# Deeper pipelining of the sorted expert blocks, with a new PSUM bank layout for logits, ranks and expert outputs and an earlier wait on the zero fills

A Trainium2 kernel in raw Bass, reviewed for correctness before it was run.

## The reference

~~~python
import numpy as np
import jax
import jax.numpy as jnp
def _softmax(x, axis=-1):
    return jax.nn.softmax(x, axis=axis)
def _gelu(x):
    return jax.nn.gelu(x, approximate=True)
def _silu(x):
    return jax.nn.silu(x)
def _sigmoid(x):
    return jax.nn.sigmoid(x)
def _layernorm(x, axis=-1, eps=1e-05):
    m = jnp.mean(x, axis=axis, keepdims=True)
    v = jnp.var(x, axis=axis, keepdims=True)
    return (x - m) / jnp.sqrt(v + eps)
def _scatter_add(tgt, idx, src, axis=0):
    return tgt.at[idx].add(src)
def _segment_sum(src, seg, n):
    return jax.ops.segment_sum(src, seg, n)
kernel_name = 'mk_decoder_postln_d1_seqx_r4_e0d5b6'
def setup_inputs(seed: int=0):
    np.random.seed(seed)
    _w = jnp.asarray
    def _rec_inputs():
        import jax
        import jax.numpy as jnp
        _rk = jax.random.key(seed)
        x = 7.22e-05 + 1 * jax.random.normal(jax.random.fold_in(_rk, 1), (2, 1024, 256), jnp.float32)
        _lenS = 1024 - jax.random.randint(jax.random.fold_in(_rk, 7), (2,), 0, max(1, 1024 // 4) + 1, jnp.int32)
        _lenS2 = 77 - jax.random.randint(jax.random.fold_in(_rk, 8), (2,), 0, max(1, 77 // 4) + 1, jnp.int32)
        _ctx_1024P = jax.random.normal(jax.random.fold_in(_rk, 11), (2, 16, 256), jnp.float32)
        _ctx_1024c = jax.random.dirichlet(jax.random.fold_in(_rk, 511), 0.3 * jnp.ones((16,), jnp.float32), (2, 77))
        _ctx_1024t = jnp.einsum('bsk,bkd->bsd', _ctx_1024c, _ctx_1024P)
        _ctx_1024t = _ctx_1024t * jax.lax.rsqrt(jnp.mean(jnp.square(_ctx_1024t)) + 1e-12) * 0.953939
        ctx_1024 = 4.13588e-05 + 0.999923 * (_ctx_1024t + 0.3 * jax.random.normal(jax.random.fold_in(_rk, 611), (2, 77, 256), jnp.float32))
        _validS = jnp.arange(1024)[None, :] < _lenS[:, None]
        _validS2 = jnp.arange(77)[None, :] < _lenS2[:, None]
        _causal = jnp.tril(jnp.ones((1024, 1024), dtype=bool))
        mask_BxSxS2_ik1 = jnp.where(jnp.broadcast_to(_validS2[:, None, :], (2, 1024, 77)), 1, 0).astype(jnp.int32)
        return (x, ctx_1024, mask_BxSxS2_ik1)
    x, ctx_1024, mask_BxSxS2_ik1 = _rec_inputs()
    def _L0_attn_setup():
        import jax, jax.numpy as jnp
        import numpy as np
        NUM_HEADS = 16
        key = jax.random.key(seed)
        kx, kq, kk, kv = jax.random.split(key, 4)
        N, S, D = (2, 1024, 256)
        scale = 1.0 / np.sqrt(D)
        x = jax.random.normal(kx, (N, S, D), dtype=jnp.float32)
        Wq = jax.random.normal(kq, (D, D), dtype=jnp.float32) * scale
        Wk = jax.random.normal(kk, (D, D), dtype=jnp.float32) * scale
        Wv = jax.random.normal(kv, (D, D), dtype=jnp.float32) * scale
        return {'x': x, 'Wq': Wq, 'Wk': Wk, 'Wv': Wv}
    _L0_attn_all = _L0_attn_setup()
    _L0_attn_in = {k: v for k, v in _L0_attn_all.items() if k in ('Wq', 'Wk', 'Wv')}
    del _L0_attn_all
    def _L0_xattn_setup():
        import jax, jax.numpy as jnp
        import numpy as np
        HID = 256
        HEADS = 16
        HEAD_DIM = HID // HEADS
        def _split_heads(x, W, b):
            B, S, _ = x.shape
            y = x @ W + b
            return y.reshape(B, S, HEADS, HEAD_DIM).transpose(0, 2, 1, 3)
        key = jax.random.key(seed)
        ks = jax.random.split(key, 12)
        B, S = (4, 512)
        inp = {'query': jax.random.normal(ks[0], (B, S, HID), dtype=jnp.float32), 'key': jax.random.normal(ks[1], (B, S, HID), dtype=jnp.float32), 'value': jax.random.normal(ks[2], (B, S, HID), dtype=jnp.float32), 'mask': jax.random.randint(ks[3], (B, S, S), 0, 2, dtype=jnp.int32), 'Wq': jax.random.normal(ks[4], (HID, HID), dtype=jnp.float32) * (1.0 / np.sqrt(HID)), 'bq': jnp.zeros((HID,), dtype=jnp.float32), 'Wk': jax.random.normal(ks[5], (HID, HID), dtype=jnp.float32) * (1.0 / np.sqrt(HID)), 'bk': jnp.zeros((HID,), dtype=jnp.float32), 'Wv': jax.random.normal(ks[6], (HID, HID), dtype=jnp.float32) * (1.0 / np.sqrt(HID)), 'bv': jnp.zeros((HID,), dtype=jnp.float32), 'Wo': jax.random.normal(ks[7], (HID, HID), dtype=jnp.float32) * (1.0 / np.sqrt(HID)), 'bo': jnp.zeros((HID,), dtype=jnp.float32)}
        return inp
    _L0_xattn_all = _L0_xattn_setup()
    _L0_xattn_in = {k: v for k, v in _L0_xattn_all.items() if k in ('Wq', 'bq', 'Wk', 'bk', 'Wv', 'bv', 'Wo', 'bo')}
    del _L0_xattn_all
    def _L0_ffn_setup():
        import jax, jax.numpy as jnp
        import numpy as np
        D_MODEL = 256
        N_EXPERTS = 8
        TOP_K = 2
        LN_EPS = 1e-05
        key = jax.random.key(seed)
        ks = jax.random.split(key, 8)
        B, S, d, E = (2, 512, D_MODEL, N_EXPERTS)
        f = 2 * d
        s_in = 0.02
        return {'x': jax.random.normal(ks[0], (B, S, d), jnp.float32), 'Wg': jax.random.normal(ks[1], (d, E), jnp.float32) * s_in, 'bg': jnp.zeros((E,), jnp.float32), 'W1': jax.random.normal(ks[2], (E, d, f), jnp.float32) * s_in, 'b1': jnp.zeros((E, f), jnp.float32), 'W2': jax.random.normal(ks[3], (E, f, d), jnp.float32) * s_in, 'b2': jnp.zeros((E, d), jnp.float32), 'gamma': jnp.ones((d,), jnp.float32), 'beta': jnp.zeros((d,), jnp.float32)}
    _L0_ffn_all = _L0_ffn_setup()
    _L0_ffn_in = {k: v for k, v in _L0_ffn_all.items() if k in ('Wg', 'bg', 'W1', 'b1', 'W2', 'b2', 'gamma', 'beta')}
    del _L0_ffn_all
    return {'x': x, 'ctx_1024': ctx_1024, 'mask_BxSxS2_ik1': mask_BxSxS2_ik1, 'L0_attn_Wq': _L0_attn_in['Wq'], 'L0_attn_Wk': _L0_attn_in['Wk'], 'L0_attn_Wv': _L0_attn_in['Wv'], 'L0_xattn_Wq': _L0_xattn_in['Wq'], 'L0_xattn_bq': _L0_xattn_in['bq'], 'L0_xattn_Wk': _L0_xattn_in['Wk'], 'L0_xattn_bk': _L0_xattn_in['bk'], 'L0_xattn_Wv': _L0_xattn_in['Wv'], 'L0_xattn_bv': _L0_xattn_in['bv'], 'L0_xattn_Wo': _L0_xattn_in['Wo'], 'L0_xattn_bo': _L0_xattn_in['bo'], 'L0_ffn_Wg': _L0_ffn_in['Wg'], 'L0_ffn_bg': _L0_ffn_in['bg'], 'L0_ffn_W1': _L0_ffn_in['W1'], 'L0_ffn_b1': _L0_ffn_in['b1'], 'L0_ffn_W2': _L0_ffn_in['W2'], 'L0_ffn_b2': _L0_ffn_in['b2'], 'L0_ffn_gamma': _L0_ffn_in['gamma'], 'L0_ffn_beta': _L0_ffn_in['beta']}
def reference(x, ctx_1024, mask_BxSxS2_ik1, L0_attn_Wq, L0_attn_Wk, L0_attn_Wv, L0_xattn_Wq, L0_xattn_bq, L0_xattn_Wk, L0_xattn_bk, L0_xattn_Wv, L0_xattn_bv, L0_xattn_Wo, L0_xattn_bo, L0_ffn_Wg, L0_ffn_bg, L0_ffn_W1, L0_ffn_b1, L0_ffn_W2, L0_ffn_b2, L0_ffn_gamma, L0_ffn_beta):
    import jax
    import jax.numpy as jnp
    def _L0_attn_ref(x, Wq, Wk, Wv):
        import jax, jax.numpy as jnp
        import numpy as np
        NUM_HEADS = 16
        N, S, D = x.shape
        H = NUM_HEADS
        hd = D // H
        q = (x @ Wq.T).reshape(N, S, H, hd).transpose(0, 2, 1, 3)
        k = (x @ Wk.T).reshape(N, S, H, hd).transpose(0, 2, 1, 3)
        v = (x @ Wv.T).reshape(N, S, H, hd).transpose(0, 2, 1, 3)
        energy = jnp.einsum('nhqd,nhkd->nhqk', q, k)
        attn = jax.nn.softmax(energy / jnp.sqrt(jnp.float32(hd)), axis=3)
        out = jnp.einsum('nhql,nhld->nhqd', attn, v)
        return out.transpose(0, 2, 1, 3).reshape(N, S, D)
    def _L0_xattn_ref(query, key, value, mask, Wq, bq, Wk, bk, Wv, bv, Wo, bo):
        import jax, jax.numpy as jnp
        import numpy as np
        HID = 256
        HEADS = 16
        HEAD_DIM = HID // HEADS
        def _split_heads(x, W, b):
            B, S, _ = x.shape
            y = x @ W + b
            return y.reshape(B, S, HEADS, HEAD_DIM).transpose(0, 2, 1, 3)
        B, S, _ = query.shape
        Q = _split_heads(query, Wq, bq)
        K = _split_heads(key, Wk, bk)
        V = _split_heads(value, Wv, bv)
        scale = 1.0 / jnp.sqrt(jnp.asarray(HEAD_DIM, dtype=Q.dtype))
        energy = jnp.einsum('bhqd,bhkd->bhqk', Q, K) * scale
        m = mask[:, None, :, :]
        energy = jnp.where(m == 0, jnp.asarray(-1000000000.0, dtype=energy.dtype), energy)
        attn = jax.nn.softmax(energy, axis=-1)
        out = jnp.einsum('bhqk,bhkd->bhqd', attn, V)
        out = out.transpose(0, 2, 1, 3).reshape(B, S, HID)
        return out @ Wo + bo
    def _L0_ffn_ref(x, Wg, bg, W1, b1, W2, b2, gamma, beta):
        import jax, jax.numpy as jnp
        import numpy as np
        D_MODEL = 256
        N_EXPERTS = 8
        TOP_K = 2
        LN_EPS = 1e-05
        logits = jnp.einsum('bsd,de->bse', x, Wg) + bg
        topk_vals, topk_idx = jax.lax.top_k(logits, TOP_K)
        topk_w = jax.nn.softmax(topk_vals, axis=-1)
        h = jax.nn.relu(jnp.einsum('bsd,edf->bsef', x, W1) + b1)
        eo = jnp.einsum('bsef,efd->bsed', h, W2) + b2
        sel = jnp.take_along_axis(eo, topk_idx[..., None], axis=2)
        mixed = jnp.sum(sel * topk_w[..., None], axis=2)
        y = mixed + x
        mu = jnp.mean(y, axis=-1, keepdims=True)
        var = jnp.mean(jnp.square(y - mu), axis=-1, keepdims=True)
        return gamma * (y - mu) * jax.lax.rsqrt(var + LN_EPS) + beta
    x = _layernorm(x + _L0_attn_ref(x, L0_attn_Wq, L0_attn_Wk, L0_attn_Wv), axis=-1)
    x = _layernorm(x + _L0_xattn_ref(x, ctx_1024, ctx_1024, mask_BxSxS2_ik1, L0_xattn_Wq, L0_xattn_bq, L0_xattn_Wk, L0_xattn_bk, L0_xattn_Wv, L0_xattn_bv, L0_xattn_Wo, L0_xattn_bo), axis=-1)
    x = _layernorm(x + _L0_ffn_ref(x, L0_ffn_Wg, L0_ffn_bg, L0_ffn_W1, L0_ffn_b1, L0_ffn_W2, L0_ffn_b2, L0_ffn_gamma, L0_ffn_beta), axis=-1)
    return x
_drawn_inputs = setup_inputs
def setup_inputs(seed=0):
    import zlib
    import numpy as np
    out = dict(_drawn_inputs(seed))
    spreads = {'L0_xattn_bq': (0.0, 0.329),
     'L0_xattn_bk': (0.0, 0.8),
     'L0_xattn_bv': (0.0, 0.1),
     'L0_xattn_bo': (0.0, 0.1),
     'L0_ffn_bg': (0.0, 0.333),
     'L0_ffn_b1': (0.0, 0.706),
     'L0_ffn_b2': (0.0, 0.1),
     'L0_ffn_gamma': (1.0, 0.2),
     'L0_ffn_beta': (0.0, 0.1)}
    factors = {}
    for name, (base, spread) in spreads.items():
        noise = np.random.default_rng([zlib.crc32(name.encode()), seed]).standard_normal(out[name].shape)
        drawn = base * np.exp(spread * noise) if base else spread * noise
        out[name] = jnp.asarray(drawn.astype(out[name].dtype))
    for name, factor in factors.items():
        out[name] = (out[name] * factor).astype(out[name].dtype)
    return out
~~~

## The kernel before

This version failed with a data race:

~~~text
RaceCondition: Single-core race (core 0)
WRITE(o2T) without proper synchronization with prior op READ(zeros) that updates filled1 to 128, but this WRITE only waited on filled1 >= 96. The prior op is SDMA packets on SWDGE queue 0 (qPoolDynamic) engines 0,1,2,3,4,5,6,7,8,9,10,11,12,13,14,15 (#46 on engine 0).
Prior Instruction I-17696 :  PL DMACopy out=[dt.bfloat16@x_sorted1_set+35328:[[40448, 128], [512, 10], [1, 512]]] in=[dt.bfloat16@zeros_set:[[1024, 128], [0, 10], [1, 512]]] queue=qPoolDynamic mode=Copy oob_is_err=True cce_op=AluOpType.bypass single_packet=False ant_dge_precooked=False  update:S[filled1]+=16
Current Instruction I-15199 : ACT Activation wait:S[o2_ready]>=2 out=[dt.float32@o2T_set+512:[[1024, 128], [1, 512]]] in=[dt.float32@bank7_set:[[512, 128], [1, 512]], 0, 1, 0] func=ActivationFunctionType.Copy  update:S[o2T_done]++1
~~~

Parts that the change does not touch are left out, as marked.

~~~python
from contextlib import ExitStack
import concourse.bass as bass
from concourse import mybir
ALU = mybir.AluOpType
ACT = mybir.ActivationFunctionType
AX_X = mybir.AxisListType.X
F32 = mybir.dt.float32
BF16 = mybir.dt.bfloat16
I32 = mybir.dt.int32
U32 = mybir.dt.uint32
P = 128
B, S, D = 2, 1024, 256
H, HD = 16, 16
SC = 77
NE, F = 8, 512
NT = B * S // P
C2 = D // P
TG = B * S // 512
GH = 4
NG = H // GH
NGRP = B * NG
KT = S // P
UNITS = 2 * NGRP
STEPS = KT * GH
VW = 32
PR = 8
EPS = 1e-5
INV4 = 0.25
MASKED = -4.0e9
NO_CAP = 3.0e38
SR = 4
FAR = 3
HALF = H // 2
VC = -(-HALF * SC // P)
VROWS = [min(P, HALF * SC - c * P) for c in range(VC)]
TURNS = [[(h, c) for c in range(VC - 1)] for h in range(2)] + [[(h, VC - 1) for h in range(2)]]
V_RUNS = []
# ... lines 38 to 44 left out
MAXROW = 96
KROWS = 98
AHEAD = 6
Q_BLOCKS = ((0, 0, 3), (48, 0, 2), (80, 0, 1))
K_BLOCKS = ((0, 0, 1), (16, 0, 1), (32, 0, 1), (48, 1, 1), (64, 1, 1), (80, 2, 1))
EC = 17
MASK_STEPS = 9
SOON = 13
LATE = 6
LOADS = len(Q_BLOCKS) + len(K_BLOCKS)
FC = F // P
HT = NT // 2
HB = (2 * S + NE * (P - 1)) // P
XROWS = (NE - 1) * S + HB * P
FILLS = 2 * NE
XB, YB = 3, 3
def build(nc, t):
    with ExitStack() as ctx:
        def sb(name, shape, dt=F32):
            return ctx.enter_context(nc.sbuf_tensor(name, shape, dt))
        def sem(name):
            return ctx.enter_context(nc.semaphore(name))
        bank = [ctx.enter_context(nc.psum_tensor(f"bank{i}", [P, 512], F32)) for i in range(4, 8)]
        quad = ctx.enter_context(nc.psum_tensor("quad", [P, 4, 512], F32))
        bank = [quad[:, i, :] for i in range(4)] + [b[:, :] for b in bank]
        scratch = {w: nc.dram_tensor(f"{w}_parts", (2 * B, 3, HD, 2 * GH * S), BF16, kind="Internal").ap()
                   for w in "qk"}
        w1d = nc.dram_tensor("w1_split", (P, NE, 2 * C2 * F), BF16, kind="Internal").ap()
        w2d = nc.dram_tensor("w2_split", (P, NE, 2 * FC * D), BF16, kind="Internal").ap()
        xs = [nc.dram_tensor(f"x_sorted{h}", (XROWS, 2 * D), BF16, kind="Internal").ap() for h in range(2)]
        ys = [nc.dram_tensor(f"y_sorted{h}", (HB * P, D), F32, kind="Internal").ap() for h in range(2)]
# ... lines 76 to 93 left out
        ctxT = context.enter_context(nc.sbuf_tensor("ctxT", [P, C2, B * SC], F32))
        k2T = context.enter_context(nc.sbuf_tensor("k2T", [P, 2, B * SC], F32))
        v2 = context.enter_context(nc.sbuf_tensor("v2", [SC, B, D], F32))
# ... lines 97 to 132 left out
        def sb1(name, shape, dt=F32):
            return first.enter_context(nc.sbuf_tensor(name, shape, dt))
# ... lines 135 to 151 left out
        def sbe(name, shape, dt=F32):
            return early.enter_context(nc.sbuf_tensor(name, shape, dt))
# ... lines 154 to 162 left out
        def sb2(name, shape, dt=F32):
            return second.enter_context(nc.sbuf_tensor(name, shape, dt))
        x1T = sb2("x1T", [P, C2, 512])
        q2T = sb2("q2T", [P, 2, 512])
        sc2 = sb2("sc2", [P, SR, H, SC])
        max2 = sb2("max2", [P, SR, H])
        sum2 = sb2("sum2", [P, SR, H])
        inv2 = sb2("inv2", [P, SR, H])
        pT = sb2("pT", [P, 2, VC, 512])
        o2T = sb2("o2T", [P, 2, 512])
        logits = sb2("logits", [P, NT, NE])
        second.close()
        xb = sb("xb", [P, XB, 2 * D], BF16)
        xbT = sb("xbT", [P, 2, 4, P], BF16)
        hid = sb("hid", [P, 2, FC, P])
        hh = sb("hh", [P, 2, FC, P], BF16)
        hl = sb("hl", [P, 2, FC, P], BF16)
        ysb = sb("ysb", [P, YB, D])
        yg = sb("yg", [P, HT, 2, D])
        b2 = sb("b2", [P, NE, D])
        loaded = {n: sem(n) for n in ("const_loaded", "soon_loaded", "late_loaded")}
        w_loaded = [sem(f"w_loaded{i}") for i in range(3)]
        xT_loaded = [sem(f"xT_loaded{i}") for i in range(TG)]
# ... lines 186 to 223 left out
        ys_stored = [sem(f"ys_stored{i}") for i in range(YB)]
        yg_loaded = [sem(f"yg_loaded{i}") for i in range(HT)]
        mixed = sem("mixed")
        block = ctx.enter_context(nc.Block())
        ORDER = [(0, 0), (0, 1), (1, 0), (1, 1), (0, 2), (0, 3), (1, 2), (1, 3)]
        MOMENTS = [o for o in ORDER if o[1] < TG - 1]
        EARLY = [(0, p) for p in range(16)] + [(1, p) for p in range(AHEAD)]
        EARLY = [EARLY[2 * i:2 * i + 2] for i in range(8)] + [[e] for e in EARLY[16:20]] + [EARLY[20:]]
        X1_BANK, Q2_BANK = [0, 6, 6, 6], [2, 6, 6, 6]
        DIVIDED = ((1,), (1, 2), (), (1,))
        START2 = (2, 3, 5)
        LOGITS = [bank[3][:, 32 * g:32 * g + 32] for g in range(TG)]
        RANKS = [bank[3][:, 128 + 128 * h:128 + 128 * h + (HT + 1) * NE].rearrange("p (n e) -> p n e", e=NE) for h in range(2)]
        NORM2 = (5, 8, 12)
        BLOCKS = 2 * HB
        MIX, FIRST, LAST, SHOWN = (HB + 6, HB + 8), (HB + 10, HB + 12), (HB + 14, HB + 15), (HB + 17, HB + 18)
        QK_JOBS, V_JOBS = 4 * TG, 2 * TG
        QK_BANK = [4 + n % 2 for n in range(QK_JOBS)]
        V_BANK = [6 + m % 2 for m in range(V_JOBS)]
        def unit_slot(k):
            return (k // 2) % 2
        @block.sync
        def _(sp):
# ... lines 247 to 263 left out
            def store_parts(n):
# ... lines 265 to 267 left out
                for part in range(3):
                    layout = {"q": "d (h j s) -> h j d s", "k": "d (j h s) -> h j d s"}[w]
                    dst = scratch[w][b * 2 + half, part, :, :].rearrange(layout, h=2, s=512)[g % 2]
                    sp.dma_start(dst, parts[:, n % 3, part, :]).then_inc(parts_stored[n % 3], 16)
            def load_group(pair, slot):
                for row, part, n in Q_BLOCKS:
# ... lines 274 to 278 left out
                sp.dma_start(vslot[slot][:, :, :, :].rearrange("p k j c -> p (k j c)"),
                             v_all[:, bass.ds(pair * 2 + slot, 1), :, :, :].rearrange("p o k j c -> p (o k j c)")).then_inc(vslot_loaded[slot], 16)
            def load_negmax(rows_done, k1):
                slot, half = unit_slot(k1), k1 % 2
                sp.wait_ge(neg_rows, rows_done)
                for part in range(2):
                    sp.dma_start(qstack[slot][MAXROW + part:MAXROW + part + 1, half, :, :],
                                 negrows[part * 16:part * 16 + 16, k1 % 2, :]).then_inc(neg_loaded, 16)
            for n in range(8):
                store_parts(n)
            for i in range(3):
                sp.wait_ge(parts_stored[i], 48 * len(range(i, 8, 3)))
            sp.wait_ge(v_done, 4)
            load_group(0, 0)
# ... lines 293 to 298 left out
            for i in range(3):
                sp.wait_ge(parts_stored[i], 48 * len(range(i, QK_JOBS, 3)))
            sp.wait_ge(v_done, V_JOBS)
            sp.wait_ge(v2_done, 1)
# ... lines 303 to 321 left out
            sp.wait_ge(o_normed, UNITS + 1)
            sp.dma_start(w1[:, :, :, :, :].rearrange("p e h c f -> p (e h c f)"), w1d.rearrange("p e n -> p (e n)")).then_inc(w_loaded_all, 16)
            sp.dma_start(w2[:, :, :, :, :].rearrange("p e h c f -> p (e h c f)"), w2d.rearrange("p e n -> p (e n)")).then_inc(w_loaded_all, 16)
            def load_block(m):
                h, i = m // HB, m % HB
                if i == 0:
                    sp.wait_ge(scattered[h], 16 * 2 * HT)
                    sp.wait_ge(tab_done, h + 1)
                if m >= XB:
                    sp.wait_ge(xb_turned, m - XB + 1)
                at = sp.value_load(tab[0:1, h, 1, i:i + 1], min_val=0, max_val=XROWS - P)
                sp.dma_start(xb[:, m % XB, :], xs[h][bass.ds(at, P), :]).then_inc(xb_loaded[m % XB], 16)
            def store_block(m):
                h, i = m // HB, m % HB
                sp.wait_ge(y_done, m + 1)
                sp.dma_start(ys[h][i * P:(i + 1) * P, :], ysb[:, m % YB, :]).then_inc(ys_stored[m % YB], 16)
            def store_tiles(g, k):
                for n in range(4 * g, 4 * g + 4):
# ... lines 340 to 361 left out
        def _(pe):
            def project(g, between=lambda: None):
                pe.wait_ge(xT_loaded[g], 16)
                for job in range(4):
# ... lines 366 to 372 left out
                    for c in range(C2):
                        between()
                        mm = pe.matmul(bank[QK_BANK[n]], w[:, c, half * P:half * P + P], xT[:, c, g * 512:g * 512 + 512],
                                       start=(c == 0), stop=(c == C2 - 1))
                    mm.then_inc(qk_ready, 1)
                if g == 0:
                    pe.wait_ge(w_loaded[2], 16)
                for pair in range(2):
# ... lines 381 to 388 left out
                    for i in range(2):
                        between()
                        tok = g * 512 + (2 * pair + i) * P
                        for c in range(C2):
                            mm = pe.matmul(bank[V_BANK[m]][:, i * D:(i + 1) * D], xT[:, c, tok:tok + P], w_in["wv"][:, c, :],
                                           start=(c == 0), stop=(c == C2 - 1))
                    mm.then_inc(v_ready, 1)
            def max_pair(u, k, p, halves=(0, 1)):
                slot, half, j, qt = unit_slot(k), k % 2, p // 4, p % 4
# ... lines 398 to 403 left out
                if e == 1:
                    mm.then_inc(max_ready, 1)
            def turn_negmax(u, k, first=False):
                if first:
# ... lines 408 to 412 left out
            def scores(u, k, i):
                slot, half, kt, j = unit_slot(k), k % 2, i // 4, i % 4
                pe.wait_ge(probs_ready, u * STEPS + i + 1)
                mm = pe.matmul(bank[4 + i % 2], kstack[slot][0:KROWS, j, kt * P:kt * P + P],
                               qstack[slot][0:KROWS, half, j, :], start=True, stop=True)
                mm.then_inc(scores_ready, 1)
                return mm
            def values(u, k, i):
# ... lines 421 to 428 left out
            for half in range(2):
                for c in range(C2):
                    mm = pe.matmul(bank[6][:, half * B * SC:(half + 1) * B * SC], w_in["cwk"][:, c, half * P:half * P + P], ctxT[:, c, :],
                                   start=(c == 0), stop=(c == C2 - 1))
            mm.then_inc(cross_ready, 1)
            for b in range(B):
                for c in range(C2):
                    mm = pe.matmul(bank[7][0:SC, b * D:(b + 1) * D], ctxT[:, c, b * SC:(b + 1) * SC], w_in["cwv"][:, c, :],
                                   start=(c == 0), stop=(c == C2 - 1))
            mm.then_inc(cross_ready, 1)
            pe.wait_ge(k2_done, 1)
            pe.wait_ge(v2_done, 1)
# ... lines 441 to 455 left out
            def turn_x1(g):
# ... lines 457 to 462 left out
                elif g > 1:
                    pe.wait_ge(y2_done, g * 4 - 4)
                for c in range(C2):
                    for i in range(4):
                        tr = pe.transpose(bank[X1_BANK[g] + c][:, i * P:i * P + P], x1[:, i, c * P:c * P + P], ident[:, :])
                    tr.then_inc(x1_turned, 1)
            def project_q2(g, half):
                if half == 0:
                    pe.wait_ge(x1T_done, g * 2 + 2)
                for c in range(C2):
                    mm = pe.matmul(bank[Q2_BANK[g] + half], w_in["cwq"][:, c, half * P:half * P + P], x1T[:, c, :], start=(c == 0), stop=(c == C2 - 1))
                mm.then_inc(q2_ready, 1)
            def scores2(n, half):
                g, i = n // 4, n % 4
# ... lines 477 to 485 left out
                if half == 1:
                    mm.then_inc(s2_ready, 1)
            def turn_probs(n, between):
                pe.wait_ge(p2_done, n + 1)
# ... lines 490 to 499 left out
            def values2(g):
                pe.wait_ge(pT_done, 12 * g + 12)
                pe.wait_ge(q2_done, min(2 * g + 4, 2 * TG))
                if g:
                    pe.wait_ge(y2_done, 4 * g)
                if g == TG - 1:
                    pe.wait_ge(x2T_done, 2 * (TG - 1))
                for half in range(2):
                    for c in range(VC):
                        mm = pe.matmul(bank[6 + half], vbd[0:VROWS[c], g // 2, half, c, :], pT[0:VROWS[c], half, c, :],
                                       start=(c == 0), stop=(c == VC - 1))
                    mm.then_inc(o2_ready, 1)
            def project_o2(g):
                pe.wait_ge(o2T_done, g * 2 + 2)
                for i in range(4):
                    for c in range(C2):
                        mm = pe.matmul(bank[6 + i // 2][:, (i % 2) * D:(i % 2 + 1) * D], o2T[:, c, i * P:i * P + P], w_in["cwo"][:, c, :],
                                       start=(c == 0), stop=(c == C2 - 1))
                    mm.then_inc(y2_ready, 1)
            def turn_x2(g):
                pe.wait_ge(x2_done, g * 4 + 4)
                if g:
                    pe.wait_ge(x2T_done, g * 2)
                else:
                    pe.wait_ge(y2_done, 4 * (TG - 1))
                for c in range(C2):
                    for i in range(4):
                        tr = pe.transpose(bank[6 + c][:, i * P:i * P + P], xres[:, 4 * g + i, c * P:c * P + P], ident[:, :])
                    tr.then_inc(x2_turned, 1)
            def logits2(g):
                pe.wait_ge(x2T_done, 2 * g + 2)
                pe.wait_ge(s2_taken, NT)
                for i in range(4):
                    for c in range(C2):
                        mm = pe.matmul(LOGITS[g][:, i * NE:(i + 1) * NE], x2T[:, c, i * P:(i + 1) * P], wg[:, c, :],
                                       start=(c == 0), stop=(c == C2 - 1))
                mm.then_inc(logits_ready, 1)
            def rank(g):
                h = g // 2
                pe.wait_ge(chosen_done, g + 1)
                if g == 0:
                    pe.wait_ge(constants_done, 2)
                for i in range(4):
                    n = 4 * (g % 2) + i
                    pe.matmul(RANKS[h][:, n, :], before16[:, :], chosen[:, 4 * g + i, :], start=(n == 0), stop=True, skip_group_check=True)
                    later = chosen[:, 4 * g + i:4 * g + i + 1, :].to_broadcast([P, HT - n, NE])
                    mm = pe.matmul(RANKS[h][:, n + 1:HT + 1, :], ones16[:, :], later, start=(n == 0), stop=True, skip_group_check=True)
                mm.then_inc(ranks_ready, 1)
            pairs = [(1, p) for p in range(AHEAD, 16)] + [(2, p) for p in range(AHEAD - 1)]
            when = [pairs[2 * m:2 * m + 2] for m in range(KT)]
            SPREAD = (1, 2, 1)
            TURN = 6
# ... lines 552 to 612 left out
            for k in range(4):
                unit(3, k, True)
            pe.wait_ge(v2_placed, 16 * len(V_RUNS))
            for n in range(NT):
                g, i = n // 4, n % 4
# ... lines 618 to 634 left out
                if i == 3:
# ... lines 636 to 638 left out
                    project_o2(g)
            def turn_block(m):
                pe.wait_ge(xb_loaded[m % XB], 16 * (m // XB) + 16)
                if m >= 2:
                    pe.wait_ge(xbT_done, m - 1)
                else:
                    pe.wait_ge(pT_done, 3 * NT)
                for c in range(4):
                    tr = pe.transpose(bank[4 + m % 2].bitcast(BF16)[:, c * P:(c + 1) * P], xb[:, m % XB, c * P:(c + 1) * P], ident16[:, :])
                tr.then_inc(xb_turned, 1)
            def hidden(m):
                h, i = m // HB, m % HB
                pe.wait_ge(tab_done, h + 1)
                e = pe.value_load(tab[0:1, h, 0, i:i + 1], min_val=0, max_val=NE - 1)
                if m == 0:
                    pe.wait_ge(w_loaded_all, 32)
                    pe.wait_ge(s2_taken, NT)
                pe.wait_ge(xbT_done, m + 1)
                if m >= 2:
                    pe.wait_ge(hid_done, FC * (m - 1))
                for fc in range(FC):
                    terms = [(half, part, c) for c in range(C2) for half, part in ((0, 0), (0, 1), (1, 0))]
                    for k, (half, part, c) in enumerate(terms):
                        mm = pe.matmul(bank[m % 2][:, fc * P:(fc + 1) * P], w1[:, bass.ds(e, 1), half, c, fc * P:(fc + 1) * P].rearrange("p o f -> p (o f)"),
                                       xbT[:, m % 2, 2 * part + c, :], start=(k == 0), stop=(k == len(terms) - 1))
                    mm.then_inc(h_ready, 1)
                return e
            def output(m, e):
                pe.wait_ge(hl_done, m + 1)
                if m >= 2:
                    pe.wait_ge(y_done, m - 1)
                terms = [(a, half, fc) for fc in range(FC) for a, half in ((hh, 0), (hl, 0), (hh, 1))]
                for k, (a, half, fc) in enumerate(terms):
                    mm = pe.matmul(bank[2][:, (m % 2) * D:(m % 2 + 1) * D], a[:, m % 2, fc, :],
                                   w2[:, bass.ds(e, 1), half, fc, :].rearrange("p o d -> p (o d)"), start=(k == 0), stop=(k == len(terms) - 1))
                mm.then_inc(y_ready, 1)
            turn_block(0)
            turn_block(1)
            expert = hidden(0)
            for m in range(BLOCKS):
                if m + 2 < BLOCKS:
                    turn_block(m + 2)
                following = hidden(m + 1) if m + 1 < BLOCKS else None
                output(m, expert)
                expert = following
                if m == 0:
                    pe.wait_ge(y2_done, NT)
                    turn_x2(TG - 1)
                    logits2(TG - 1)
                elif m == 1:
                    rank(2)
                elif m == 2:
                    rank(3)
        @block.vector
        def _(dve):
            def split(n):
# ... lines 695 to 719 left out
            def negate(u, k):
                m, hi, low = rowmax[:, k % 2, :], negparts[:, k % 2, 0:16], negparts[:, k % 2, 16:32]
                dve.wait_ge(max_taken, u * 16 + 18)
                dve.tensor_scalar(hi, m, -1.0, None, ALU.mult).then_inc(neg_hi, 1)
                dve.wait_ge(neg_hi, u + 1)
                dve.scalar_tensor_tensor(low, m, -1.0, hi, ALU.mult, ALU.subtract).then_inc(neg_parts, 1)
# ... lines 726 to 743 left out
            def start_moments(lo, hi):
# ... lines 745 to 749 left out
                link(dve.tensor_tensor(row[T0], me, mo, ALU.subtract))
                dve.tensor_scalar(row[MEAN], row[MEAN], 0.5, None, ALU.mult).then_inc(chain, 1)
                dve.tensor_tensor(row[T0], row[T0], row[T0], ALU.mult).then_inc(chain, 1)
                links[0] += 2
# ... lines 754 to 765 left out
            def add_attention(tiles):
                marks = {}
                for n in list(tiles) + [None]:
# ... lines 769 to 772 left out
                    for m in [m for m in marks if n is None or m < n]:
                        dve.wait_ge(chain, marks.pop(m))
                        bn = dve.bn_stats(stats[:, m, :], xres[:, m, :])
                return bn
# ... lines 777 to 803 left out
            def residual2(g):
                dve.wait_ge(x1b_done, 4 * g + 4)
                for i in range(5):
                    n = 4 * g + i
                    if i < 4:
                        dve.wait_ge(y2_ready, (n | 1) + 1)
                        dve.tensor_tensor(xres[:, n, :], bank[6 + i // 2][:, (i % 2) * D:(i % 2 + 1) * D], xres[:, n, :], ALU.add).then_inc(y2_done, 1)
                    if i:
                        dve.wait_ge(y2_done, n)
                        bn = dve.bn_stats(stats[:, n - 1, :], xres[:, n - 1, :])
                return bn
# ... lines 815 to 818 left out
            def top_two(g):
                tiles = slice(4 * g, 4 * g + 4)
                dve.wait_ge(logits_ready, g + 1)
                dve.tensor_tensor(logits[:, tiles, :], LOGITS[g].rearrange("p (n e) -> p n e", e=NE),
                                  bg[:, :].rearrange("p (o e) -> p o e", o=1).to_broadcast([P, 4, NE]), ALU.add).then_inc(logits_taken, 1)
                dve.wait_ge(logits_taken, g + 1)
                for n in range(4 * g, 4 * g + 4):
                    mx = dve.max(top[:, n, :], logits[:, n, :])
# ... lines 827 to 829 left out
                link(mx)
                link(dve.tensor_copy(topf[:, tiles, :], topi[:, tiles, :]))
                for j in range(2):
                    pk = dve.tensor_tensor(pick[:, j, tiles, :], iota[:, 0:NE].rearrange("p (o e) -> p o e", o=1).to_broadcast([P, 4, NE]),
                                           topf[:, tiles, j:j + 1].to_broadcast([P, 4, NE]), ALU.is_equal)
                link(pk)
                dve.tensor_tensor(chosen[:, tiles, :], pick[:, 0, tiles, :], pick[:, 1, tiles, :], ALU.add).then_inc(chosen_done, 1)
            def place_x(g):
                tiles, own, h = slice(4 * g, 4 * g + 4), slice(4 * (g % 2), 4 * (g % 2) + 4), g // 2
                dve.wait_ge(ranks_ready, g + 1)
                link(dve.tensor_tensor(spot[:, own, :], RANKS[h][:, own, :], ebase[:, :].rearrange("p (o e) -> p o e", o=1).to_broadcast([P, 4, NE]), ALU.add))
                for j in range(2):
                    ml = dve.tensor_tensor(spots[:, j, own, :], pick[:, j, tiles, :], spot[:, own, :], ALU.mult)
                link(ml)
                link(dve.tensor_reduce(place[:, :, tiles], spots[:, :, own, :], AX_X, ALU.add))
                dve.tensor_copy(xplace[:, :, tiles], place[:, :, tiles]).then_inc(xplace_done, 1)
            def tables(h):
                tiles = slice(HT * h, HT * h + HT)
                count, ends, shrink, starts, delta = (blocks[:, i, :] for i in range(5))
                total = RANKS[h][:, HT, :]
# ... lines 850 to 862 left out
                link(dve.scalar_tensor_tensor(table[:, 1, :], iota[:, 0:HB], float(P), rows_at[:, :], ALU.mult, ALU.add))
                dve.tensor_copy(tab[:, h, :, :], table[:, :, :]).then_inc(tab_done, 1)
                for j in range(2):
                    ml = dve.tensor_tensor(spots[:, j, :, :], pick[:, j, tiles, :], delta.rearrange("p (o e) -> p o e", o=1).to_broadcast([P, HT, NE]), ALU.mult)
# ... lines 867 to 881 left out
            def split_hidden(m):
                dve.wait_ge(hid_done, FC * m + FC)
                if m >= 2:
                    dve.wait_ge(y_ready, m - 1)
                dve.tensor_copy(hh[:, m % 2, :, :], hid[:, m % 2, :, :]).then_inc(hh_done, 1)
                dve.wait_ge(hh_done, m + 1)
                dve.tensor_tensor(hl[:, m % 2, :, :], hid[:, m % 2, :, :], hh[:, m % 2, :, :], ALU.subtract).then_inc(hl_done, 1)
            def keep_y(m):
                h, i = m // HB, m % HB
                e = dve.value_load(tab[0:1, h, 0, i:i + 1], min_val=0, max_val=NE - 1)
                dve.wait_ge(y_ready, m + 1)
                if m == 0:
                    dve.wait_ge(b2_loaded, 16)
                if m >= YB:
                    dve.wait_ge(ys_stored[m % YB], 16 * (m // YB))
                dve.tensor_tensor(ysb[:, m % YB, :], bank[2][:, (m % 2) * D:(m % 2 + 1) * D],
                                  b2[:, bass.ds(e, 1), :].rearrange("p o d -> p (o d)"), ALU.add).then_inc(y_done, 1)
            def mix(g):
                h = g // 2
                for n in range(4 * g, 4 * g + 4):
                    dve.wait_ge(yg_loaded[n % HT], 32 * h + 32)
                    ins = dve.scalar_tensor_tensor(acc[:, n, :], yg[:, n % HT, 0, :], gw[:, n, 2:3], xres[:, n, :], ALU.mult, ALU.add)
                link(ins)
                for n in range(4 * g, 4 * g + 4):
                    ins = dve.scalar_tensor_tensor(acc[:, n, :], yg[:, n % HT, 1, :], gw[:, n, 3:4], acc[:, n, :], ALU.mult, ALU.add)
                ins.then_inc(mixed, 1)
                dve.wait_ge(mixed, g + 1)
# ... lines 909 to 1008 left out
                    dve.tensor_scalar(acc[:, n, :], acc[:, n, :], lnv[:, MEAN, n:n + 1], lnv[:, RSTD, n:n + 1],
                                      ALU.subtract, ALU.mult).then_inc(last_done, 1)
            for m in range(BLOCKS):
                split_hidden(m)
                if m:
                    keep_y(m - 1)
                if m == 1:
                    low_x2(TG - 1)
                    top_two(TG - 1)
                elif m == 2:
                    place_x(2)
                elif m == 3:
                    place_x(3)
                    tables(1)
                elif m == 5:
                    weigh(1)
                for g in range(2):
                    if m == MIX[g]:
                        mix(g)
                    if m == FIRST[g]:
                        first_norm(g)
# ... lines 1030 to 1036 left out
        def _(act):
            def high(n):
                act.wait_ge(qk_ready, n + 1)
                if n >= 3:
                    act.wait_ge(parts_stored[n % 3], 48 * (n // 3))
                act.activation(parts[:, n % 3, 0, :], bank[QK_BANK[n]], ACT.Copy).then_inc(hi_done, 1)
            def keep_values(m):
                act.wait_ge(v_ready, m + 1)
# ... lines 1045 to 1081 left out
            def keep_turned(n):
# ... lines 1083 to 1085 left out
                for j, chunks in enumerate(TURNS):
# ... lines 1087 to 1092 left out
                    dst = pT[0:rows_, half, c:c + k, i * P:i * P + P] if j < 2 else pT[0:rows_, :, c, i * P:i * P + P]
                    act.activation(dst, bank[4 + m % 2][0:rows_, 0:k * P].rearrange("p (k q) -> p k q", q=P), ACT.Copy).then_inc(pT_done, 1)
            def keep_x1T(g):
                for c in range(C2):
                    act.wait_ge(x1_turned, g * 2 + c + 1)
                    if g:
                        act.wait_ge(q2_ready, g * 2)
                    act.activation(x1T[:, c, :], bank[X1_BANK[g] + c], ACT.Copy).then_inc(x1T_done, 1)
            def keep_q2(g):
                for half in range(2):
                    act.wait_ge(q2_ready, g * 2 + half + 1)
                    if g:
                        act.wait_ge(s2_ready, g * 4)
                    act.activation(q2T[:, half, :], bank[Q2_BANK[g] + half], ACT.Identity, bias=cbq[:, half:half + 1]).then_inc(q2_done, 1)
            def keep_o2(g):
                for half in range(2):
                    act.wait_ge(o2_ready, g * 2 + half + 1)
                    if g:
                        act.wait_ge(y2_ready, g * 4)
                    act.activation(o2T[:, half, :], bank[6 + half], ACT.Copy).then_inc(o2T_done, 1)
            def keep_x2(g):
                if g:
                    act.wait_ge(logits_ready, g)
                for c in range(C2):
                    act.wait_ge(x2_turned, 2 * g + c + 1)
                    act.activation(x2T[:, c, :], bank[6 + c], ACT.Copy).then_inc(x2T_done, 1)
                for n in range(4 * g, 4 * g + 4):
                    act.activation(xrow[:, n, 0:D], xres[:, n, :], ACT.Copy).then_inc(xrow_done, 1)
            def unit(it, k, last):
                u = it * 4 + k
# ... lines 1123 to 1137 left out
                act.wait_ge(o_turned, u + 1)
                act.activation(outT[:, :], bank[6], ACT.Copy).then_inc(o_copied, 1)
            for i in range(2):
                exps(0, 0, i)
# ... lines 1142 to 1150 left out
                    keep_x1T(g + 1)
                if g == TG - 1 and i < 3:
                    keep_x2(i)
                if i == 3:
                    keep_o2(g)
                if n + FAR - 1 < NT:
                    exp2(n + FAR - 1)
            def keep_block(m):
                act.wait_ge(xb_turned, m + 1)
                if m >= 2:
                    act.wait_ge(h_ready, FC * (m - 1))
                act.activation(xbT[:, m % 2, :, :], bank[4 + m % 2].bitcast(BF16)[:, 0:4 * P].rearrange("p (c q) -> p c q", q=P), ACT.Copy).then_inc(xbT_done, 1)
            def relu(m):
                h, i = m // HB, m % HB
                act.wait_ge(tab_done, h + 1)
                e = act.value_load(tab[0:1, h, 0, i:i + 1], min_val=0, max_val=NE - 1)
                if m >= 2:
                    act.wait_ge(hl_done, m - 1)
                for fc in range(FC):
                    act.wait_ge(h_ready, FC * m + fc + 1)
                    act.activation(hid[:, m % 2, fc, :], bank[m % 2][:, fc * P:(fc + 1) * P], ACT.Relu, bias=b1[:, bass.ds(e, 1), fc]).then_inc(hid_done, 1)
            def exp_gap(h):
                act.wait_ge(gap_done, h + 1)
                act.activation(gw[:, HT * h:HT * h + HT, 1], gw[:, HT * h:HT * h + HT, 0], ACT.Exp).then_inc(gap_exp, 1)
            def finish_tiles(g):
                act.wait_ge(mom_done, MOMENTS.index((1, g)) + 1)
                for n in range(4 * g, 4 * g + 4):
                    act.activation(acc[:, n, :], acc[:, n, :], ACT.Identity, bias=lnv[:, 6, n:n + 1], scale=lnv[:, 2, n:n + 1]).then_inc(out_done, 1)
            exp_gap(0)
            keep_block(0)
            keep_block(1)
            for m in range(BLOCKS):
                relu(m)
                if m + 2 < BLOCKS:
                    keep_block(m + 2)
                if m == 0:
                    keep_x2(TG - 1)
                elif m == 4:
                    exp_gap(1)
                for g in range(2):
                    if m == LAST[g]:
                        finish_tiles(g)
            finish_tiles(2)
        @block.gpsimd
        def _(pool):
            pool.memset(v_all[:, :, :, :, HD:HD + 1], 1.0).then_inc(v_zeroed, 1)
            pool.wait_ge(v_zeroed, 1)
# ... lines 1198 to 1237 left out
            def fill_sorted(q):
                h, i = q // NE, q % NE
                lo, hi = i * (XROWS // P) // NE, (i + 1) * (XROWS // P) // NE
                pool.dma_start(xs[h].rearrange("(p r) c -> p r c", p=P)[:, lo:hi, :],
                               zeros[:, :].bitcast(BF16)[:, 0:2 * D].rearrange("p (o c) -> p o c", o=1).to_broadcast([P, hi - lo, 2 * D])).then_inc(filled[h], 16)
            WEIGHTS = ((w1raw, w1two, t["w1"].rearrange("e (c p) f -> e p c f", p=P), w1d),
                       (w2raw, w2two, t["w2"].rearrange("e (c p) f -> e p c f", p=P), w2d))
# ... lines 1245 to 1260 left out
            pool.wait_ge(zeros_set, 1)
            for k in range(2):
                fetch_weights(0, k)
            for e in range(NE):
                for k in range(2):
                    fill_sorted(2 * e + k)
                    split_weights(e, k)
                    if e + 1 < NE:
                        fetch_weights(e + 1, k)
            def root(k, lo, hi):
                pool.wait_ge(root_wanted, k)
                pool.tensor_tensor(lnv[:, 5, lo:hi], lnv[:, 1, lo:hi], power[:, lo:hi], ALU.pow).then_inc(root_done, 1)
            def add_bias2(n):
                pool.wait_ge(x1_done, n // 4 * 4 + 4)
                pool.tensor_tensor(xres[:, n, :], x1[:, n % 4, :], rows["cbo"][:, :], ALU.add).then_inc(x1b_done, 1)
            def over_heads(v):
                return v.rearrange("p (h o) -> p h o", o=1).to_broadcast([P, H, SC])
            def shift(n):
                pool.wait_ge(s2_max, n + 1)
# ... lines 1280 to 1302 left out
                if n in NORM2:
                    j = NORM2.index(n)
                    root(3 + j, 4 * j, 4 * j + 4)
                if n + 4 < NT:
                    add_bias2(n + 4)
            def scatter(g):
                h = g // 2
                pool.wait_ge(xplace_done, g + 1)
                for n in range(4 * g, 4 * g + 4):
                    if n % HT == 0:
                        pool.wait_ge(filled[h], 16 * NE)
                    pool.wait_ge(xlow_done, n + 1)
                    for j in range(2):
                        pool.indirect_dma_start(xs[h], bass.IndirectOffsetOnAxis(ap=xplace[:, j, n:n + 1], axis=0), xrow[:, n, :], None).then_inc(scattered[h], 16)
            def gather(h):
                pool.wait_ge(yplace_done, h + 1)
                for i in range(YB):
                    pool.wait_ge(ys_stored[i], 16 * len(range(i, (h + 1) * HB, YB)))
                for i in range(HT):
                    n = HT * h + i
                    if h and i % 4 == 0:
                        pool.wait_ge(mixed, i // 4 + 1)
                    for j in range(2):
                        pool.indirect_dma_start(yg[:, i, j, :], None, ys[h], bass.IndirectOffsetOnAxis(ap=yplace[:, j, n:n + 1], axis=0)).then_inc(yg_loaded[i], 16)
            def add_beta(g):
                pool.wait_ge(mixed, g + 1)
# ... lines 1329 to 1341 left out
            def moments(k, g):
# ... lines 1343 to 1361 left out
                else:
                    link(rs)
                    link(pool.tensor_tensor(a, mean, rstd, ALU.mult))
                    pool.tensor_scalar(lnv[:, 6, lo:hi], a, -1.0, None, ALU.mult).then_inc(mom_done, 1)
            for k, g in MOMENTS:
                if (k, g) == (0, 2):
# ... lines 1368 to 1375 left out
def kernel(**inputs):
# ... lines 1377 to 1382 left out
    arrays = {
# ... lines 1384 to 1394 left out
        "iota": np.tile(np.arange(HB, dtype=np.float32), (P, 1)),
# ... lines 1396 to 1398 left out
    t = {n: nc.dram_tensor(f"in_{n}", a.shape, mybir.dt.from_np(a.dtype), kind="ExternalInput").ap() for n, a in arrays.items()}
    t["out"] = nc.dram_tensor("out_y", (B * S, D), F32, kind="ExternalOutput").ap()
# ... lines 1401 to 1404 left out
~~~

## The change

The expert phase now runs its first matmul two blocks ahead of its second. It uses three hidden-activation banks, three `xbT` slots and four `xb` slots, so that TensorE has work while ScalarE and VectorE finish a block. Logits, ranks and expert outputs move to separate PSUM banks or phases, so that no engine reads a bank while TensorE writes it. GpSimd now waits for all zero fills right after the weight loop, so that the later owner of the `zeros` bytes is ordered behind the fills.

~~~diff
--- before.py
+++ after.py
@@ -56,9 +56,9 @@
 HT = NT // 2
 HB = (2 * S + NE * (P - 1)) // P
 XROWS = (NE - 1) * S + HB * P
 FILLS = 2 * NE
-XB, YB = 3, 3
+XB, YB = 4, 3
 def build(nc, t):
     with ExitStack() as ctx:
         def sb(name, shape, dt=F32):
             return ctx.enter_context(nc.sbuf_tensor(name, shape, dt))
@@ -172,9 +172,9 @@
         o2T = sb2("o2T", [P, 2, 512])
         logits = sb2("logits", [P, NT, NE])
         second.close()
         xb = sb("xb", [P, XB, 2 * D], BF16)
-        xbT = sb("xbT", [P, 2, 4, P], BF16)
+        xbT = sb("xbT", [P, 3, 4, P], BF16)
         hid = sb("hid", [P, 2, FC, P])
         hh = sb("hh", [P, 2, FC, P], BF16)
         hl = sb("hl", [P, 2, FC, P], BF16)
         ysb = sb("ysb", [P, YB, D])
@@ -231,10 +231,11 @@
         EARLY = [EARLY[2 * i:2 * i + 2] for i in range(8)] + [[e] for e in EARLY[16:20]] + [EARLY[20:]]
         X1_BANK, Q2_BANK = [0, 6, 6, 6], [2, 6, 6, 6]
         DIVIDED = ((1,), (1, 2), (), (1,))
         START2 = (2, 3, 5)
-        LOGITS = [bank[3][:, 32 * g:32 * g + 32] for g in range(TG)]
-        RANKS = [bank[3][:, 128 + 128 * h:128 + 128 * h + (HT + 1) * NE].rearrange("p (n e) -> p n e", e=NE) for h in range(2)]
+        LOGITS = [bank[i][:, 0:4 * NE] for i in (0, 1, 2, 3)]
+        RANKS = [bank[3][:, 128 * h:128 * h + (HT + 1) * NE].rearrange("p (n e) -> p n e", e=NE) for h in range(2)]
+        Y_BANK = (6, 7)
         NORM2 = (5, 8, 12)
         BLOCKS = 2 * HB
         MIX, FIRST, LAST, SHOWN = (HB + 6, HB + 8), (HB + 10, HB + 12), (HB + 14, HB + 15), (HB + 17, HB + 18)
         QK_JOBS, V_JOBS = 4 * TG, 2 * TG
@@ -536,8 +537,11 @@
                 mm.then_inc(logits_ready, 1)
             def rank(g):
                 h = g // 2
                 pe.wait_ge(chosen_done, g + 1)
+                if h:
+                    pe.wait_ge(tab_done, h)
+                    pe.wait_ge(logits_taken, TG)
                 if g == 0:
                     pe.wait_ge(constants_done, 2)
                 for i in range(4):
                     n = 4 * (g % 2) + i
@@ -653,37 +657,43 @@
                 if m == 0:
                     pe.wait_ge(w_loaded_all, 32)
                     pe.wait_ge(s2_taken, NT)
                 pe.wait_ge(xbT_done, m + 1)
-                if m >= 2:
-                    pe.wait_ge(hid_done, FC * (m - 1))
+                if m >= 3:
+                    pe.wait_ge(hid_done, FC * (m - 2))
+                else:
+                    pe.wait_ge(logits_taken, m + 1)
                 for fc in range(FC):
                     terms = [(half, part, c) for c in range(C2) for half, part in ((0, 0), (0, 1), (1, 0))]
                     for k, (half, part, c) in enumerate(terms):
-                        mm = pe.matmul(bank[m % 2][:, fc * P:(fc + 1) * P], w1[:, bass.ds(e, 1), half, c, fc * P:(fc + 1) * P].rearrange("p o f -> p (o f)"),
-                                       xbT[:, m % 2, 2 * part + c, :], start=(k == 0), stop=(k == len(terms) - 1))
-                    mm.then_inc(h_ready, 1)
+                        mm = pe.matmul(bank[m % 3][:, fc * P:(fc + 1) * P], w1[:, bass.ds(e, 1), half, c, fc * P:(fc + 1) * P].rearrange("p o f -> p (o f)"),
+                                       xbT[:, m % 3, 2 * part + c, :], start=(k == 0), stop=(k == len(terms) - 1))
+                mm.then_inc(h_ready, 1)
                 return e
             def output(m, e):
                 pe.wait_ge(hl_done, m + 1)
                 if m >= 2:
                     pe.wait_ge(y_done, m - 1)
+                elif m == 1:
+                    pe.wait_ge(x2T_done, C2 * TG)
+                else:
+                    pe.wait_ge(y2_done, NT)
                 terms = [(a, half, fc) for fc in range(FC) for a, half in ((hh, 0), (hl, 0), (hh, 1))]
                 for k, (a, half, fc) in enumerate(terms):
-                    mm = pe.matmul(bank[2][:, (m % 2) * D:(m % 2 + 1) * D], a[:, m % 2, fc, :],
+                    mm = pe.matmul(bank[Y_BANK[m % 2]][:, 0:D], a[:, m % 2, fc, :],
                                    w2[:, bass.ds(e, 1), half, fc, :].rearrange("p o d -> p (o d)"), start=(k == 0), stop=(k == len(terms) - 1))
                 mm.then_inc(y_ready, 1)
-            turn_block(0)
-            turn_block(1)
-            expert = hidden(0)
+            for m in range(3):
+                turn_block(m)
+            experts = [hidden(0), hidden(1)]
             for m in range(BLOCKS):
+                if m + 3 < BLOCKS:
+                    turn_block(m + 3)
                 if m + 2 < BLOCKS:
-                    turn_block(m + 2)
-                following = hidden(m + 1) if m + 1 < BLOCKS else None
-                output(m, expert)
-                expert = following
+                    experts.append(hidden(m + 2))
+                output(m, experts.pop(0))
                 if m == 0:
-                    pe.wait_ge(y2_done, NT)
+                    pe.wait_ge(y_done, 1)
                     turn_x2(TG - 1)
                     logits2(TG - 1)
                 elif m == 1:
                     rank(2)
@@ -835,9 +845,9 @@
                 link(pk)
                 dve.tensor_tensor(chosen[:, tiles, :], pick[:, 0, tiles, :], pick[:, 1, tiles, :], ALU.add).then_inc(chosen_done, 1)
             def place_x(g):
                 tiles, own, h = slice(4 * g, 4 * g + 4), slice(4 * (g % 2), 4 * (g % 2) + 4), g // 2
-                dve.wait_ge(ranks_ready, g + 1)
+                dve.wait_ge(ranks_ready, 2 * h + 2)
                 link(dve.tensor_tensor(spot[:, own, :], RANKS[h][:, own, :], ebase[:, :].rearrange("p (o e) -> p o e", o=1).to_broadcast([P, 4, NE]), ALU.add))
                 for j in range(2):
                     ml = dve.tensor_tensor(spots[:, j, own, :], pick[:, j, tiles, :], spot[:, own, :], ALU.mult)
                 link(ml)
@@ -893,9 +903,9 @@
                 if m == 0:
                     dve.wait_ge(b2_loaded, 16)
                 if m >= YB:
                     dve.wait_ge(ys_stored[m % YB], 16 * (m // YB))
-                dve.tensor_tensor(ysb[:, m % YB, :], bank[2][:, (m % 2) * D:(m % 2 + 1) * D],
+                dve.tensor_tensor(ysb[:, m % YB, :], bank[Y_BANK[m % 2]][:, 0:D],
                                   b2[:, bass.ds(e, 1), :].rearrange("p o d -> p (o d)"), ALU.add).then_inc(y_done, 1)
             def mix(g):
                 h = g // 2
                 for n in range(4 * g, 4 * g + 4):
@@ -1014,11 +1024,10 @@
                     keep_y(m - 1)
                 if m == 1:
                     low_x2(TG - 1)
                     top_two(TG - 1)
-                elif m == 2:
+                elif m == 3:
                     place_x(2)
-                elif m == 3:
                     place_x(3)
                     tables(1)
                 elif m == 5:
                     weigh(1)
@@ -1156,37 +1165,37 @@
                 if n + FAR - 1 < NT:
                     exp2(n + FAR - 1)
             def keep_block(m):
                 act.wait_ge(xb_turned, m + 1)
-                if m >= 2:
-                    act.wait_ge(h_ready, FC * (m - 1))
-                act.activation(xbT[:, m % 2, :, :], bank[4 + m % 2].bitcast(BF16)[:, 0:4 * P].rearrange("p (c q) -> p c q", q=P), ACT.Copy).then_inc(xbT_done, 1)
+                if m >= 3:
+                    act.wait_ge(h_ready, m - 2)
+                act.activation(xbT[:, m % 3, :, :], bank[4 + m % 2].bitcast(BF16)[:, 0:4 * P].rearrange("p (c q) -> p c q", q=P), ACT.Copy).then_inc(xbT_done, 1)
             def relu(m):
                 h, i = m // HB, m % HB
                 act.wait_ge(tab_done, h + 1)
                 e = act.value_load(tab[0:1, h, 0, i:i + 1], min_val=0, max_val=NE - 1)
                 if m >= 2:
                     act.wait_ge(hl_done, m - 1)
+                act.wait_ge(h_ready, m + 1)
                 for fc in range(FC):
-                    act.wait_ge(h_ready, FC * m + fc + 1)
-                    act.activation(hid[:, m % 2, fc, :], bank[m % 2][:, fc * P:(fc + 1) * P], ACT.Relu, bias=b1[:, bass.ds(e, 1), fc]).then_inc(hid_done, 1)
+                    act.activation(hid[:, m % 2, fc, :], bank[m % 3][:, fc * P:(fc + 1) * P], ACT.Relu, bias=b1[:, bass.ds(e, 1), fc]).then_inc(hid_done, 1)
             def exp_gap(h):
                 act.wait_ge(gap_done, h + 1)
                 act.activation(gw[:, HT * h:HT * h + HT, 1], gw[:, HT * h:HT * h + HT, 0], ACT.Exp).then_inc(gap_exp, 1)
             def finish_tiles(g):
                 act.wait_ge(mom_done, MOMENTS.index((1, g)) + 1)
                 for n in range(4 * g, 4 * g + 4):
                     act.activation(acc[:, n, :], acc[:, n, :], ACT.Identity, bias=lnv[:, 6, n:n + 1], scale=lnv[:, 2, n:n + 1]).then_inc(out_done, 1)
             exp_gap(0)
-            keep_block(0)
-            keep_block(1)
+            for m in range(3):
+                keep_block(m)
             for m in range(BLOCKS):
                 relu(m)
-                if m + 2 < BLOCKS:
-                    keep_block(m + 2)
-                if m == 0:
+                if m == 1:
                     keep_x2(TG - 1)
-                elif m == 4:
+                if m + 3 < BLOCKS:
+                    keep_block(m + 3)
+                if m == 4:
                     exp_gap(1)
                 for g in range(2):
                     if m == LAST[g]:
                         finish_tiles(g)
@@ -1266,8 +1275,10 @@
                     fill_sorted(2 * e + k)
                     split_weights(e, k)
                     if e + 1 < NE:
                         fetch_weights(e + 1, k)
+            for h in range(2):
+                pool.wait_ge(filled[h], 16 * NE)
             def root(k, lo, hi):
                 pool.wait_ge(root_wanted, k)
                 pool.tensor_tensor(lnv[:, 5, lo:hi], lnv[:, 1, lo:hi], power[:, lo:hi], ALU.pow).then_inc(root_done, 1)
             def add_bias2(n):
@@ -1308,10 +1319,8 @@
             def scatter(g):
                 h = g // 2
                 pool.wait_ge(xplace_done, g + 1)
                 for n in range(4 * g, 4 * g + 4):
-                    if n % HT == 0:
-                        pool.wait_ge(filled[h], 16 * NE)
                     pool.wait_ge(xlow_done, n + 1)
                     for j in range(2):
                         pool.indirect_dma_start(xs[h], bass.IndirectOffsetOnAxis(ap=xplace[:, j, n:n + 1], axis=0), xrow[:, n, :], None).then_inc(scattered[h], 16)
             def gather(h):
~~~

## The check

The check is the build for the chip, then a run in the instruction-level simulator with its race detector on. The run must end, and the outputs must be finite and agree with the reference within bounds. The ways it can end:

A. it passes
B. a data race: two accesses to the same memory (SBUF, PSUM or DRAM) that nothing orders, a PSUM bank conflict among them
C. a semaphore race: a wait that different increments can meet, or an increment or clear that is not ordered with a wait and can change what the wait sees
D. deadlock or hang: instructions wait on each other for ever, whether the build finds the cycle, the simulator stops, or the run times out
E. NaN or inf turns up in an output or on the way
F. wrong values: finite, but they differ from the reference by more than the check allows
G. a read of memory that was never written or still holds another tile's data, or an access out of bounds
H. the build refuses the kernel: no space, an operand or instruction that the hardware rules do not allow, or a check of the builder such as low-precision accumulation
I. the chip stops the program with an error

## The review, before the run

**The reported race.** `o2T` reuses the bytes of `zeros`.
- GpSimd now runs `pool.wait_ge(filled[h], 16 * NE)` for both halves. Eight fills of 16 make 128, the full count.
- `shift(n)` follows on GpSimd and feeds exp, `turn_probs`, `values2` and `o2_ready`, so `keep_o2` is ordered behind the wait.
- Dropping the wait in `scatter` is safe, because the same engine has already waited.

**SBUF overlay.** Offsets are bytes from the base of `second`.
- `xb` is 0–4096, exactly `x1T`. `xbT` is 4096–7168, inside `q2T`.
- `hid`, `hh`, `hl` and `ysb` end at 18432, over the tail of `q2T` and `sc2`.
- `yg` ends at 34816 and `b2` at 43008, inside `pT`. `o2T` and `logits` (from 49152) are untouched, and `second` ended at 53760, so space does not grow.
- `load_block(0)` waits on `tab_done`. That follows `logits2`, which waits `s2_taken, NT`, so the `x1T` reads are over. Block 3 is issued behind it on the same queue.

**Hidden banks 0–2.**
- Blocks 0, 1 and 2 wait `logits_taken` 1, 2 and 3, which frees LOGITS 0–2.
- Block m≥3 waits `hid_done` 4(m-2), so relu(m-3) has finished with the bank.
- `h_ready` now counts once per block, and both visible waits changed with it (`m + 1`, `m - 2`). ScalarE no longer reads a bank that TensorE is filling.
- `xbT[m % 3]` is rewritten after `h_ready >= m-2`, so hidden(m-3) has read it.

**Banks 6 and 7.**
- output(0) waits `y2_done, NT`. `turn_x2(3)` waits `y_done, 1`. output(1) waits `x2T_done` 8. Later blocks wait `y_done, m - 1`.
- Every reader is finished before the next write.

**Bank 3.**
- LOGITS[3] (columns 0–31) overlaps RANKS[0] (0–71). TensorE passed `tab_done >= 1` in hidden(0) before `logits2(3)`, and `tables(0)` consumes the totals before that increment.
- rank(2) waits `logits_taken, TG`.
- The Trainium skill's PSUM page says a start matmul clears the written bits of the whole bank. Only the n==0 rank matmuls start, the second one sets columns 1–8 of the table, and no logits group falls in bank 3 between the two ranks of a half.

**Startup cycle hunt.**
- relu(1) needs `h_ready` 2, which is issued before the loop.
- split_hidden(1), keep_y(0), `y_done` 1, `turn_x2(3)`, ScalarE `keep_x2` at m==1, `logits2(3)`, `top_two(3)` and rank(2) then follow in order, with no edge back.
- keep_block(3) precedes relu(1), and its `turn_block(3)` comes before TensorE's `y_done` wait.
- place_x(2) and place_x(3) at VectorE m==3 need `ranks_ready` 4. rank(3) ends TensorE trip 2 and needs split_hidden(2), keep_y(0) and chosen 4.

**Steady state.**
- `turn_block(m+3)` needs `xbT_done` m+2, from keep_block(m+1), which follows relu(m-2).
- `load_block(m+4)` needs `xb_turned` m+1. Raising XB to 4 keeps the old slack.
- Up to three expert registers are live, held in the list and popped in order.

**Least trusted.** `dve.wait_ge(ranks_ready, 2 * h + 2)` for h=0 is the weakest place. place_x(0) now needs rank(1), which needs `chosen_done` 2. If the omitted VectorE order put place_x(0) before top_two(1), or before softmax work that TensorE needs ahead of rank(1), it would hang. In the old layout the logits shared bank 3 with the ranks, so rank(0) and rank(1) had to run with no logits group between them. That suggests top_two(1) comes first. The omitted sync loop that interleaves loads and stores is the second such place.

Numerics are unchanged.

Chances: A 0.66, B 0.12, C 0.02, D 0.11, E 0.01, F 0.04, G 0.02, H 0.02, I 0.00.

Forecast: A

## The result

The version passed the check. It also gave the right result on a Trainium2 chip.

## Why

**The `zeros` bytes.** The version before failed on this. The prior DMA moved `filled1` to 128, so it was the eighth fill of half 1. The report's `[512, 10]` and offset 35328 fit `q = 15`: `lo` is 69, `hi` is 79, and 69 × 512 = 35328. The write waited `o2_ready>=2`, which is `keep_o2(0)` with `half = 1`. There the full wait on `filled[1]` sat in `scatter`, reached at `n = 8`, too late for `o2T`.

Now `pool.wait_ge(filled[h], 16 * NE)` stands for both halves straight after the weight loop, and GpSimd reaches its later work, such as `shift(n)`, only past it. The chain from there to `o2_ready` runs partly through left-out lines. That the detector no longer reports the pair shows the chain is complete.

**Bank 6 and the ScalarE order.** Bank 6 now holds both the output of block 0 and the transposes of `turn_x2(TG - 1)`. TensorE therefore waits `pe.wait_ge(y_done, 1)` before those transposes.

`y_done` 1 comes from `keep_y(0)`, which VectorE issues in trip 1 after `split_hidden(1)`, and that needs `relu(1)`. Had `keep_x2(TG - 1)` stayed in ScalarE trip 0, it would stand before `relu(1)` on ScalarE and wait for transposes that need `relu(1)`. That is a deadlock (not run).

In trip 1 the order matters again. `keep_x2` comes before `keep_block(4)`. Reversed, `keep_block(4)` would wait for `turn_block(4)`. TensorE issues that after `logits2(TG - 1)`, which waits for `x2T_done` 8 from the `keep_x2` queued behind it (not run).

**Earlier users of banks 6 and 7.** `output(0)` waits `y2_done, NT`. The reads of the first three `turn_x2` groups are closed earlier in TensorE's order, because `values2(TG - 1)` waits `x2T_done, 2 * (TG - 1)`. From block 2 on, `y_done, m - 1` covers the reader two blocks back.

**Hidden banks.** Block m ≥ 3 writes `bank[m % 3]` after `hid_done, FC * (m - 2)`, which is the end of `relu(m-3)`. Blocks 0 to 2 wait `logits_taken, m + 1`, matching the logits in banks 0 to 2. One `h_ready` increment per block now agrees with `m + 1` in `relu` and `m - 2` in `keep_block`. Keeping either old `FC *` count would have left waits that the new total of 46 increments does not reach in time (not run).

**Bank 3.** `rank(0)` and `rank(1)` accumulate into one table, and only the `n == 0` matmuls start. The Trainium skill's PSUM page says a starting matmul clears the written bits of the whole bank in its quadrants. A logits group in bank 3 between the two ranks would turn later additions into overwrites.

Of the logits groups, only `LOGITS[3]` uses bank 3, in trip 0, after the `tab_done` increment of `tables(0)` and before `rank(2)`. `rank` waits `logits_taken, TG` for the second half, and `place_x` waits `2 * h + 2`, so VectorE does not read the bank while the second rank writes it.

**Overlay.** `xb` grew to 4096 bytes, the size of `x1T`. Its first load waits `tab_done`, behind `s2_taken, NT`.

**Not settled.** The old layout let engines use different columns of one bank together, for example the two halves of bank 2. Whether the old version would also have failed there is not shown, since the `o2T` report came first. The VectorE order that places `top_two(1)` and `place_x(0)` is left out; that the run ended shows that `top_two(1)` comes before `place_x(0)`.

## On a chip

A simulator pass does not by itself show that real timing keeps two engines off one PSUM bank and quadrant, which the Trainium skill's PSUM page says ends in error 1004 and wrong data. Here a run on a Trainium2 chip also gave the right result, and the code's semaphores order the bank users that can be seen. How many chip runs were made is not shown.

## The review in hindsight

The forecast of A was right. The deciding step was the startup hunt: "relu(1) needs `h_ready` 2, which is issued before the loop." It ruled out a cycle through the new `y_done` wait, the most dangerous new edge.

The chain it gave is right. It named `keep_block(3)` but not `keep_block(4)`, whose place behind `keep_x2` in the same trip is what avoids a second cycle.

"Every reader is finished before the next write" was also asserted for banks 6 and 7 without the earlier `turn_x2` readers. The line in `values2` that waits `x2T_done, 2 * (TG - 1)` closes them.

The argument that in the old layout the ranks "had to run with no logits group between them" leaned on a version that had failed before its values were known. The review did mark that place as the least trusted.

## What to carry to other kernels

When a buffer reuses bytes that a DMA still reads, wait for the DMA's full count on an engine whose later work leads to the new writer, and check each semaphore in the chain between them. A wait placed only before the DMA's data is used does not by itself protect the source bytes.

When a PSUM bank gets a new owner, list its last readers and writers from every phase. Then replay the first few trips of each engine in code order, because a new wait can need work that another engine has queued behind a wait for this engine's later work.

When an increment moves from per piece to per block, change every wait on that semaphore with it.
